# A change to a kernel

A Trainium2 kernel in Tile for eight cores. Each change is traced through the code before it is run; then its result is given, and at the end why.

## The inputs

From the reference program:

~~~python
kernel_name = 'mk_macaron_d1_jaxref_r4_5dcc6d'
~~~

The reference program's inputs, by name, type and shape, before any split over the cores:

~~~text
L0_attn_x: bfloat16 [2, 2048, 256]
L0_attn_Wq: bfloat16 [256, 256]
L0_attn_bq: bfloat16 [256]
L0_attn_Wk: bfloat16 [256, 256]
L0_attn_bk: bfloat16 [256]
L0_attn_Wv: bfloat16 [256, 256]
L0_attn_bv: bfloat16 [256]
L0_attn_Wo: bfloat16 [256, 256]
L0_attn_bo: bfloat16 [256]
L0_ffn_router_w: bfloat16 [4, 256]
L0_ffn_rn_g: bfloat16 [256]
L0_ffn_rn_b: bfloat16 [256]
L0_ffn_w1: bfloat16 [4, 256, 512]
L0_ffn_ln_g: bfloat16 [4, 512]
L0_ffn_ln_b: bfloat16 [4, 512]
L0_ffn_w2: bfloat16 [4, 512, 256]
L0_ffn_on_g: bfloat16 [256]
L0_ffn_on_b: bfloat16 [256]
~~~

## The kernel

This version passes the check below.

~~~python
import numpy as np
import ml_dtypes
from contextlib import ExitStack
import concourse.bass as bass
import concourse.tile as tile
from concourse import mybir
from concourse.libnrt import TRN2_NUM_CORES_PER_NODE, PhysicalAddress, get_dma_mask_from_physical, logical_to_physical_core_id
BF = mybir.dt.bfloat16
F32 = mybir.dt.float32
AF = mybir.ActivationFunctionType
ALU = mybir.AluOpType
AX = mybir.AxisListType
P = 128
D = 256
E = 4
HF = 512
NT = 4
EPS = 1e-5
def input_shard_spec():
    return {"L0_attn_x": ("core_a", ("core_b", "hbm"), None)}
N_ENG = 8
def _route(logical, node):
    phys = logical_to_physical_core_id(logical, node, trn_type="TRN2")
    rank = logical % 8
    root = logical_to_physical_core_id(logical - rank, node, trn_type="TRN2")
    legal = get_dma_mask_from_physical(phys, root)
    eng = [e for e in range(16) if legal >> e & 1][:N_ENG]
    assert len(eng) == N_ENG, (len(eng), phys, root)
    pa = PhysicalAddress.from_phys(root)
    return phys, (rank, pa.rid, pa.pnc, sum(1 << e for e in eng))
def _routes():
    tables = [dict(_route(lg, node) for lg in range(TRN2_NUM_CORES_PER_NODE)) for node in range(2)]
    same = tables[0] == tables[1]
    n = TRN2_NUM_CORES_PER_NODE * (1 if same else 2)
    def pick(arm):
        return tables[0 if same else arm.node_id_4 & 1][arm.pa.phys]
    return n, pick
def _consts():
    ident = np.eye(P)
    causal = (np.arange(P)[:, None] <= np.arange(P)[None, :]).astype(np.float64)
    blk = (np.arange(P)[:, None] // 16 == np.arange(P)[None, :] // 16).astype(np.float64)
    e0 = np.zeros((P, P))
    e0[0, :] = 1.0
    rt = (np.arange(P)[:, None] % 16 == np.arange(16)[None, :]).astype(np.float64)
    c = np.concatenate([ident, causal, blk, e0, rt], axis=1)
    return c.astype(ml_dtypes.bfloat16)
def _prefix_tables():
    out = np.zeros((8, P, P))
    for me in range(8):
        for r in range(8):
            if r // 4 == me // 4 and r < me:
                for n in range(16):
                    out[me, r * 16 + n, n::16] = 1.0
    return out.astype(ml_dtypes.bfloat16)
def kernel(tc, ins, outs):
    nc = tc.nc
    out = outs[0]
    x_d = ins["L0_attn_x"]
    consts_d = nc.inline_tensor(_consts(), name="consts")
    pref_d = nc.inline_tensor(_prefix_tables(), name="prefix")
    nc.scalar.preload_act_table_set("natural_log_exp_and_others")
    with ExitStack() as ctx:
        cp = ctx.enter_context(tc.tile_pool(name="cp", bufs=1))
        wk = ctx.enter_context(tc.tile_pool(name="wk", bufs=2))
        ps = ctx.enter_context(tc.tile_pool(name="ps", bufs=1, space=bass.MemoryType.PSUM))
        def bank(tag):
            return ps.tile([P, 512], F32, tag=tag, name=tag, bufs={"m": 4, "o": 2, "y": 2}[tag])
        def tbank(tag):
            return bank(tag)[:].bitcast(BF)
        pinned = [False]
        def mm(*args, **kw):
            i = nc.tensor.matmul(*args, **kw)
            if pinned[0]:
                tc.keep_in_program_order(i)
        def tr(*args, **kw):
            i = nc.tensor.transpose(*args, **kw)
            if pinned[0]:
                tc.keep_in_program_order(i)
        xb = cp.tile([P, NT, D], BF, name="xb")
        nc.sync.dma_start(out=xb[:], in_=x_d[0].rearrange("(t p) d -> p t d", p=P))
        cst = cp.tile([P, 4 * P + 16], BF, name="cst")
        nc.scalar.dma_start(out=cst[:], in_=consts_d[:, :])
        ident, causal, blk, e0 = (cst[:, i * P:(i + 1) * P] for i in range(4))
        rt = cst[:, 512:528]
        prm = cp.tile([16, P], BF, name="prm")
        nc.scalar.dma_start(out=prm[0:8], in_=ins["L0_ffn_router_w"].rearrange("e (k p) -> (e k) p", p=P))
        bt = cp.tile([P, HF], BF, name="bt")
        for e in range(E):
            nc.scalar.dma_start(out=bt[32 * e:32 * e + 1], in_=ins["L0_ffn_ln_b"][e:e + 1])
        w1 = cp.tile([P, E, 2, HF], BF, name="w1")
        for e in range(2):
            nc.sync.dma_start(out=w1[:, e], in_=ins["L0_ffn_w1"][e].rearrange("(k p) h -> p k h", p=P))
        nc.sync.dma_start(out=w1[:, 2:4].rearrange("p e k h -> p (e k) h"), in_=ins["L0_ffn_w1"][2:4].rearrange("e (k p) h -> p (e k) h", p=P))
        nc.gpsimd.dma_start(out=prm[8:10], in_=ins["L0_ffn_rn_g"].rearrange("(k p) -> k p", p=P))
        nc.gpsimd.dma_start(out=prm[10:12], in_=ins["L0_ffn_rn_b"].rearrange("(k p) -> k p", p=P))
        nc.gpsimd.dma_start(out=prm[12:14], in_=ins["L0_attn_bq"].rearrange("(k p) -> k p", p=P))
        nc.gpsimd.dma_start(out=prm[14:16], in_=ins["L0_attn_bk"].rearrange("(k p) -> k p", p=P))
        gb = cp.tile([P, E, HF], BF, name="gb")
        nc.sync.dma_start(out=gb[:].rearrange("p e h -> p (e h)"), in_=ins["L0_ffn_ln_g"].rearrange("e h -> (e h)").partition_broadcast(P))
        w2 = cp.tile([P, E, 4, D], BF, name="w2")
        nc.sync.dma_start(out=w2[:].rearrange("p e c d -> p (e c) d"), in_=ins["L0_ffn_w2"].rearrange("e (c p) d -> p (e c) d", p=P))
        ong = cp.tile([P, D], BF, name="ong")
        onb = cp.tile([P, D], BF, name="onb")
        bob = cp.tile([P, D], BF, name="bob")
        nc.sync.dma_start(out=ong[:], in_=ins["L0_ffn_on_g"][:].partition_broadcast(P))
        nc.sync.dma_start(out=onb[:], in_=ins["L0_ffn_on_b"][:].partition_broadcast(P))
        nc.sync.dma_start(out=bob[:], in_=ins["L0_attn_bo"][:].partition_broadcast(P))
        wat = cp.tile([P, 4, 2, D], BF, name="wat")
        for i, n in enumerate(("Wk", "Wv", "Wq", "Wo")):
            nc.sync.dma_start(out=wat[:, i], in_=ins["L0_attn_" + n].rearrange("(o p) d -> p o d", p=P))
        kvb = cp.tile([P, 512], BF, name="kvb")
        nc.sync.dma_start(out=kvb[:, 0:256], in_=ins["L0_attn_bk"][:].partition_broadcast(P))
        nc.sync.dma_start(out=kvb[:, 256:512], in_=ins["L0_attn_bv"][:].partition_broadcast(P))
        pid = nc.sync.partition_id()
        rw = cp.tile([P, P], BF, name="rw")
        nc.sync.dma_start(out=rw[:], in_=pref_d[bass.ds(pid, 1), :, :].rearrange("o p f -> (o p) f"))
        eps_t = cp.tile([P, 1], F32, name="eps_t")
        nc.vector.memset(eps_t[:], EPS)
        ones = cp.tile([P, 1], BF, name="ones")
        nc.vector.memset(ones[:], 1.0)
        rneg = cp.tile([P, E, P], BF, name="rneg")
        amat = cp.tile([P, E, P], BF, name="amat")
        nc.vector.memset(rneg[:], 0.0)
        for e in range(E):
            nc.vector.memset(rneg[32 * e:32 * e + 1, e], -1.0)
        stdt = cp.tile([P, 4, 2, P], BF, name="stdt")
        nc.vector.memset(stdt[:].rearrange("p a j q -> p (a j q)"), 0.0)
        onef = cp.tile([P, P], F32, name="onef")
        nc.vector.memset(onef[:], 1.0 / D)
        thr = cp.tile([P, 4, 4], F32, name="thr")
        nc.gpsimd.memset(thr[:], 0.0)
        for i in range(1, 4):
            nc.gpsimd.memset(thr[:, i, 0:i], 1e-37)
        def rsqrt(dst, src, scale=1.0):
            n = src.shape[-1]
            ln = wk.tile([P, n], F32, tag="ln%d" % n, name="ln", bufs=3)
            nc.scalar.activation(out=ln[:], in_=src, func=AF.Ln, bias=eps_t[:], scale=scale)
            nc.scalar.activation(out=dst, in_=ln[:], func=AF.Exp, scale=-0.5)
        def ln_a(src, hf):
            ts = [2 * hf, 2 * hf + 1]
            st = wk.tile([P, 2, 6], F32, tag="st", name="st")
            mv = wk.tile([P, 2, 2], F32, tag="mv", name="mv")
            r1 = wk.tile([P, 2], F32, tag="r1", name="r1")
            for j, t in enumerate(ts):
                nc.vector.bn_stats(out=st[:, j], in_=src[:, t])
                nc.vector.bn_aggr(out=mv[:, j], in_=st[:, j])
            rsqrt(r1[:], mv[:, :, 1])
            h = wk.tile([P, 2, D], BF, tag="h", name="h")
            for j, t in enumerate(ts):
                nc.vector.tensor_scalar(out=h[:, j], in0=src[:, t], scalar1=mv[:, j, 0:1], scalar2=r1[:, j:j + 1], op0=ALU.subtract, op1=ALU.mult)
            return h, mv, r1
        def ln_b(h):
            hT = wk.tile([P, 2, 256], BF, tag="hT", name="hT")
            tp = tbank("m")
            for j in range(2):
                for k in range(2):
                    tr(tp[:, k * 256 + j * P:k * 256 + (j + 1) * P], h[:, j, k * P:(k + 1) * P], ident)
            nc.scalar.copy(out=hT[:].rearrange("p a b -> p (a b)"), in_=tp[:, 0:512])
            return hT
        def ln_ratio(mv, r1):
            u = wk.tile([P, 2], F32, tag="u", name="u")
            ratio = wk.tile([P, 2], F32, tag="ratio", name="ratio")
            nc.vector.tensor_tensor(out=u[:], in0=mv[:, :, 1], in1=r1[:], op=ALU.mult)
            nc.vector.tensor_tensor(out=u[:], in0=u[:], in1=r1[:], op=ALU.mult)
            rsqrt(ratio[:], u[:])
            return ratio
        def gather(cc, hf, x3, allx, outv):
            sl = slice(2 * hf, 2 * hf + 2)
            n_arms, arms = _routes()
            for arm in tc.SwitchCoreId([mybir.EngineType.Pool, mybir.EngineType.SP], n=n_arms):
                rank, rid, pnc, mask = arms(arm)
                if rank == 0:
                    cc.wait_entry_barrier(synchronizes=[allx[:, :, sl]])
                    nc.sync.dma_start(out=outv[:, 0, sl], in_=x3[:, sl])
                    cc.wait_inc(cc.sems[hf], 7 * N_ENG, acquire=[allx[:, 1:8, sl]])
                    for t in range(2 * hf, 2 * hf + 2):
                        nc.sync.dma_start(out=outv[:, 1:8, t], in_=allx[:, 1:8, t])
                else:
                    cc.remote_dma(allx[:, rank, sl], x3[:, sl], remote_sem=cc.sems[hf], pid=pnc, routing_id=rid, dma_engine_mask=mask)
        w1c = cp.tile([P, E, 2, HF], BF, name="w1c")
        msum = cp.tile([P, E, 2], F32, name="msum")
        mneg = cp.tile([P, E, 2], F32, name="mneg")
        def centre(e):
            for k in range(2):
                if (e, k) in ((0, 0), (2, 0), (3, 0)):
                    nc.vector.tensor_reduce(out=msum[:, e, k:k + 1], in_=w1[:, e, k], axis=AX.X, op=ALU.add)
                else:
                    junk = wk.tile([P, HF], BF, tag="junk", name="junk")
                    nc.scalar.activation(out=junk[:], in_=w1[:, e, k], func=AF.Copy, accum_out=msum[:, e, k:k + 1])
            nc.vector.tensor_scalar(out=mneg[:, e], in0=msum[:, e], scalar1=-1.0 / HF, scalar2=None, op0=ALU.mult)
            for k in range(2):
                if e < 2:
                    nc.vector.tensor_scalar(out=w1c[:, e, k], in0=w1[:, e, k], scalar1=mneg[:, e, k:k + 1], scalar2=None, op0=ALU.add)
                else:
                    nc.gpsimd.tensor_scalar(out=w1c[:, e, k], in0=w1[:, e, k], scalar1=mneg[:, e, k:k + 1], scalar2=1.0, op0=ALU.add, op1=ALU.mult)
        w1g = cp.tile([P, E, 2, HF], BF, name="w1g")
        gram = cp.tile([P, E, 3, P], BF, name="gram")
        w1ts = {}
        def prep_t(e):
            w1t = wk.tile([P, 4, 2, P], BF, tag="w1t", name="w1t", bufs=3)
            w1ts[e] = w1t
            tp = tbank("y")
            for c in range(4):
                for k in range(2):
                    tr(tp[:, (c * 2 + k) * P:(c * 2 + k + 1) * P], w1c[:, e, k, c * P:(c + 1) * P], ident)
            nc.scalar.copy(out=w1t[:].rearrange("p c k f -> p (c k f)"), in_=tp[:, 0:1024])
        def prep_g(e):
            w1t = w1ts[e]
            ga = bank("m")
            for c in range(4):
                mm(ga[:, 0:256], lhsT=w1t[:, c, 1], rhs=w1t[:, c].rearrange("p k f -> p (k f)"), start=(c == 0), stop=(c == 3))
            for c in range(4):
                mm(ga[:, 256:384], lhsT=w1t[:, c, 0], rhs=w1t[:, c, 0], start=(c == 0), stop=(c == 3))
            nc.scalar.copy(out=gram[:, e, 1:3].rearrange("p a f -> p (a f)"), in_=ga[:, 128:384])
            nc.scalar.activation(out=gram[:, e, 0], in_=ga[:, 0:128], func=AF.Copy, scale=2.0)
        def prep_w(e):
            for k in range(2):
                wp = bank("m")
                if k == 0:
                    mm(wp[:], lhsT=amat[:, e], rhs=w1c[:, e, 0], start=True, stop=True)
                else:
                    mm(wp[:], lhsT=rneg[:, e], rhs=w1c[:, e, 0], start=True, stop=False)
                    mm(wp[:], lhsT=ident, rhs=w1c[:, e, 1], start=False, stop=True)
                nc.vector.tensor_tensor(out=w1g[:, e, k], in0=wp[:], in1=gb[:, e], op=ALU.mult)
            row = slice(32 * e, 32 * e + 1)
            nc.gpsimd.tensor_copy(out=w1g[row, e, 0], in_=bt[row])
        zero = cp.tile([P, 512], BF, name="zero")
        nc.vector.memset(zero[:], 0.0)
        for i in range(14):
            mm(bank("m")[:], lhsT=zero[:, 0:P], rhs=zero[:], start=True, stop=True)
        def spread(hT, eng):
            hx = wk.tile([P, E, 256], BF, tag="hx", name="hx")
            eng.tensor_copy(out=hx[:], in_=hT[:, 0:1].to_broadcast([P, E, 256]))
            return hx
        h0 = ln_a(xb, 0)
        centre(0)
        hT0 = ln_b(h0[0])
        prep_t(0)
        par = cp.tile([P, 2], F32, name="par")
        nc.vector.tensor_tensor(out=amat[:], in0=rneg[:], in1=ident.unsqueeze(1).to_broadcast([P, E, P]), op=ALU.add)
        hx0 = spread(hT0, nc.vector)
        h1 = ln_a(xb, 1)
        centre(1)
        prep_g(0)
        hT1 = ln_b(h1[0])
        hx1 = spread(hT1, nc.vector)
        centre(2)
        prep_t(1)
        centre(3)
        nc.vector.tensor_reduce(out=par[:], in_=blk.rearrange("p (g j f) -> p j g f", j=2, f=16), axis=AX.XY, op=ALU.max)
        ln1 = [(hT0, hx0, lambda: ln_ratio(h0[1], h0[2]), h0[2]), (hT1, hx1, lambda: ln_ratio(h1[1], h1[2]), h1[2])]
        cb = whl = xT = ong5 = onb5 = bqkf = bkp = None
        def params():
            nonlocal cb, whl, xT, ong5, onb5, bqkf, bkp
            prt = tbank("o")
            tr(prt[:, 0:16], prm[:], ident[0:16, 0:16])
            prf = cp.tile([P, 16], F32, name="prf")
            nc.vector.tensor_copy(out=prf[:], in_=prt[:, 0:16])
            prb = cp.tile([P, 12], BF, name="prb")
            nc.vector.tensor_copy(out=prb[:], in_=prf[:, 0:12])
            wrf = prf[:, 0:8].rearrange("p (e k) -> p k e", k=2)
            wrb = prb[:, 0:8].rearrange("p (e k) -> p k e", k=2)
            rnb = prb[:, 10:12]
            bqkf = prf[:, 12:16].rearrange("p (a k) -> p a k", k=2)
            wg = cp.tile([P, 2, E], F32, name="wg")
            for k in range(2):
                nc.vector.tensor_scalar(out=wg[:, k], in0=wrf[:, k], scalar1=prf[:, 8 + k:9 + k], scalar2=None, op0=ALU.mult)
            cb_ps = bank("o")
            for k in range(2):
                mm(cb_ps[:, 0:4], lhsT=rnb[:, k:k + 1].to_broadcast([P, P]), rhs=wrb[:, k], start=(k == 0), stop=(k == 1))
            for k in range(2):
                mm(cb_ps[:, 4:8], lhsT=onef[:], rhs=wg[:, k], start=(k == 0), stop=(k == 1))
            cb = cp.tile([P, 8], F32, name="cb")
            nc.vector.tensor_copy(out=cb[:], in_=cb_ps[:, 0:8])
            wgc = cp.tile([P, 2, E], F32, name="wgc")
            nc.vector.tensor_tensor(out=wgc[:], in0=wg[:], in1=cb[:, 4:8].unsqueeze(1).to_broadcast([P, 2, E]), op=ALU.subtract)
            whl = cp.tile([P, 2, 2, E], BF, name="whl")
            nc.vector.tensor_copy(out=whl[:, 0], in_=wgc[:])
            nc.vector.tensor_tensor(out=whl[:, 1], in0=wgc[:], in1=whl[:, 0], op=ALU.subtract)
            xT = cp.tile([P, 2, 512], BF, name="xT")
            tp = tbank("m")
            for t in range(NT):
                for k in range(2):
                    tr(tp[:, k * 512 + t * P:k * 512 + (t + 1) * P], xb[:, t, k * P:(k + 1) * P], ident)
            nc.scalar.copy(out=xT[:].rearrange("p a b -> p (a b)"), in_=tp[:, 0:1024])
            ong5 = cp.tile([P, D], F32, name="ong5")
            onb5 = cp.tile([P, D], F32, name="onb5")
            nc.gpsimd.tensor_scalar(out=ong5[:], in0=ong[:], scalar1=0.5, scalar2=0.0, op0=ALU.mult, op1=ALU.add)
            nc.gpsimd.tensor_scalar(out=onb5[:], in0=onb[:], scalar1=0.5, scalar2=0.0, op0=ALU.mult, op1=ALU.add)
            bkp = cp.tile([P, 2], F32, name="bkp")
        def ffn(get_ln, src_b5, done, first, flush=None, hooks={}):
            hx, aas, gts, lns, accs, grs, vps = {}, {}, {}, {}, {}, {}, {}
            def quad(hf, e):
                hT = lns[hf][0]
                up = bank("m")
                mm(up[:, 0:256], lhsT=gram[:, e, 2], rhs=hT[:, 0], start=True, stop=False)
                mm(up[:, 0:256], lhsT=gram[:, e, 0], rhs=hT[:, 1], start=False, stop=True)
                mm(up[:, 256:512], lhsT=gram[:, e, 1], rhs=hT[:, 1], start=True, stop=True)
                tt = wk.tile([P, 2, 256], BF, tag="tt", name="tt", bufs=4)
                nc.vector.tensor_tensor(out=tt[:].rearrange("p k f -> p (k f)"), in0=up[:], in1=hT[:].rearrange("p k f -> p (k f)"), op=ALU.mult)
                if hf not in vps:
                    vps[hf] = bank("o")
                for j in range(2):
                    for k in range(2):
                        mm(vps[hf][:, j * 4 + e:j * 4 + e + 1], lhsT=tt[:, k, j * P:(j + 1) * P], rhs=ones[:], start=(k == 0), stop=(k == 1))
            def std(hf):
                ph = hf if first else 2 + hf
                ln = wk.tile([P, 8], F32, tag="lns", name="lns")
                nc.scalar.activation(out=ln[:], in_=vps[hf][:, 0:8], func=AF.Ln, bias=eps_t[:], scale=1.0 / HF)
                nc.scalar.activation(out=stdt[:, ph].rearrange("p j (e q) -> p j e q", q=32)[:, :, :, 0], in_=ln[:].rearrange("p (j e) -> p j e", j=2), func=AF.Exp, scale=0.5)
                sp = tbank("m")
                for j in range(2):
                    tr(sp[:, j * P:(j + 1) * P], stdt[:, ph, j], ident)
                for e in range(E):
                    row = slice(32 * e, 32 * e + 1)
                    if e % 2:
                        nc.vector.tensor_copy(out=hx[hf][row, e], in_=sp[row, 0:256])
                    else:
                        nc.scalar.copy(out=hx[hf][row, e], in_=sp[row, 0:256])
                gr = wk.tile([P, 2, E], F32, tag="gr", name="gr")
                nc.scalar.activation(out=gr[:].rearrange("p j e -> p (j e)"), in_=ln[:], func=AF.Exp, scale=-0.5)
                grs[hf] = gr
            def scales(hf):
                nc.vector.tensor_tensor(out=grs[hf][:], in0=grs[hf][:], in1=gts[hf][:], op=ALU.mult)
            def w1_part(u):
                hf, e = divmod(u, 4)
                hT = lns[hf][0]
                a = wk.tile([P, 4, 256], BF, tag="a", name="a", bufs=4)
                aas[u] = a
                for b in range(2):
                    hid = bank("m")
                    for cc in range(2):
                        c = 2 * b + cc
                        mm(hid[:, cc * 256:(cc + 1) * 256], lhsT=w1g[:, e, 1, c * P:(c + 1) * P], rhs=hT[:, 1], start=True, stop=False)
                        mm(hid[:, cc * 256:(cc + 1) * 256], lhsT=w1g[:, e, 0, c * P:(c + 1) * P], rhs=hx[hf][:, e], start=False, stop=True)
                    dst = a[:, 2 * b:2 * b + 2].rearrange("p c f -> p (c f)")
                    if b == 0:
                        nc.scalar.activation(out=dst, in_=hid[:], func=AF.Relu)
                    else:
                        nc.vector.tensor_scalar(out=dst, in0=hid[:], scalar1=0.0, scalar2=None, op0=ALU.max)
            def router(hf):
                hT, _, get_ratio, r1 = lns[hf]
                ratio = get_ratio()
                lgp = bank("y")
                for j in range(2):
                    n = 0
                    for k in range(2):
                        lhs = xT[:, k, (2 * hf + j) * P:(2 * hf + j + 1) * P] if first else hT[:, k, j * P:(j + 1) * P]
                        for s in range(2):
                            mm(lgp[:, j * 4:(j + 1) * 4], lhsT=lhs, rhs=whl[:, s, k], start=(n == 0), stop=(n == 3))
                            n += 1
                if first:
                    rr = wk.tile([P, 2], F32, tag="rr", name="rr")
                    nc.vector.tensor_tensor(out=rr[:], in0=ratio[:], in1=r1[:], op=ALU.mult)
                else:
                    rr = ratio
                lg = wk.tile([P, 2, E], F32, tag="lg", name="lg")
                nc.vector.tensor_tensor(out=lg[:], in0=lgp[:, 0:8].rearrange("p (t e) -> p t e", e=4), in1=rr[:].unsqueeze(2).to_broadcast([P, 2, E]), op=ALU.mult)
                nc.vector.tensor_tensor(out=lg[:], in0=lg[:], in1=cb[:, 0:4].unsqueeze(1).to_broadcast([P, 2, E]), op=ALU.add)
                mx = wk.tile([P, 2], F32, tag="mx", name="mx")
                nc.vector.tensor_reduce(out=mx[:], in_=lg[:], axis=AX.X, op=ALU.max)
                nc.vector.tensor_tensor(out=lg[:], in0=lg[:], in1=mx[:].unsqueeze(2).to_broadcast([P, 2, E]), op=ALU.subtract)
                ex = wk.tile([P, 2, E], F32, tag="ex", name="ex")
                nc.scalar.activation(out=ex[:], in_=lg[:], func=AF.Exp)
                df = wk.tile([P, 2, 4, 4], F32, tag="df", name="df")
                for j in range(2):
                    nc.vector.tensor_tensor(out=df[:, j], in0=lg[:, j].unsqueeze(2).to_broadcast([P, 4, 4]), in1=lg[:, j].unsqueeze(1).to_broadcast([P, 4, 4]), op=ALU.subtract)
                nc.vector.tensor_tensor(out=df[:], in0=df[:], in1=thr[:].unsqueeze(1).to_broadcast([P, 2, 4, 4]), op=ALU.is_ge)
                wins = wk.tile([P, 2, E], F32, tag="wins", name="wins")
                nc.vector.tensor_reduce(out=wins[:], in_=df[:], axis=AX.X, op=ALU.add)
                zs = wk.tile([P, 2], F32, tag="zs", name="zs")
                nc.vector.tensor_reduce(out=zs[:], in_=ex[:], axis=AX.X, op=ALU.add)
                gt = wk.tile([P, 2, E], F32, tag="gt", name="gt")
                nc.vector.scalar_tensor_tensor(out=gt[:], in0=wins[:], scalar=2.5, in1=ex[:], op0=ALU.is_ge, op1=ALU.mult)
                s2 = wk.tile([P, 2], F32, tag="s2", name="s2")
                nc.vector.tensor_reduce(out=s2[:], in_=gt[:], axis=AX.X, op=ALU.add)
                nc.vector.scalar_tensor_tensor(out=s2[:], in0=zs[:], scalar=1e-8, in1=s2[:], op0=ALU.mult, op1=ALU.add)
                nc.vector.reciprocal(out=s2[:], in_=s2[:])
                nc.vector.tensor_tensor(out=gt[:], in0=gt[:], in1=s2[:].unsqueeze(2).to_broadcast([P, 2, E]), op=ALU.mult)
                gts[hf] = gt
            def w2_part(u):
                hf, e = divmod(u, 4)
                if e == 0:
                    accs[hf] = wk.tile([P, 2, D], F32, tag="acc", name="acc")
                acc, gt, a = accs[hf], grs[hf], aas[u]
                ob = bank("o")
                os_ = [ob[:, 0:256], ob[:, 256:512]]
                for j in range(2):
                    for c in range(4):
                        mm(os_[j], lhsT=a[:, c, j * P:(j + 1) * P], rhs=w2[:, e, c], start=(c == 0), stop=(c == 3))
                for j in range(2):
                    if e == 0:
                        nc.scalar.activation(out=acc[:, j], in_=os_[j], func=AF.Copy, scale=gt[:, j, e:e + 1])
                    elif e < 3 and u != 6:
                        tmp = wk.tile([P, D], F32, tag="tmp", name="tmp", bufs=4)
                        nc.scalar.activation(out=tmp[:], in_=os_[j], func=AF.Copy, scale=gt[:, j, e:e + 1])
                        nc.gpsimd.tensor_tensor(out=acc[:, j], in0=tmp[:], in1=acc[:, j], op=ALU.add)
                    else:
                        nc.vector.scalar_tensor_tensor(out=acc[:, j], in0=os_[j], scalar=gt[:, j, e:e + 1], in1=acc[:, j], op0=ALU.mult, op1=ALU.add)
                if e == 3:
                    st = wk.tile([P, 2, 6], F32, tag="st", name="st")
                    mv = wk.tile([P, 2, 2], F32, tag="mv", name="mv")
                    r1 = wk.tile([P, 2], F32, tag="r1o", name="r1o")
                    for j in range(2):
                        nc.vector.bn_stats(out=st[:, j], in_=acc[:, j])
                        nc.vector.bn_aggr(out=mv[:, j], in_=st[:, j])
                    rsqrt(r1[:], mv[:, :, 1])
                    for j in range(2):
                        nc.vector.scalar_tensor_tensor(out=acc[:, j], in0=acc[:, j], scalar=mv[:, j, 0:1], in1=ong5[:], op0=ALU.subtract, op1=ALU.mult)
                        done(2 * hf + j, acc[:, j], r1[:, j:j + 1], src_b5)
                    flush(hf)
            pinned[0] = False
            lns[0] = get_ln(0)
            hx[0] = lns[0][1]
            if first:
                lns[1] = get_ln(1)
                hx[1] = lns[1][1]
                for e in range(E):
                    quad(0, e)
                    quad(1, e)
                    if e < 3:
                        prep_g(e + 1)
                    if e < 2:
                        prep_t(e + 2)
                        prep_w(e)
                std(0)
                w1_part(0)
                std(1)
                params()
                nc.vector.tensor_scalar(out=bkp[:], in0=bqkf[:, 1], scalar1=par[:, 1:2], scalar2=None, op0=ALU.mult)
                router(0)
                scales(0)
                prep_w(2)
                w1_part(1)
                router(1)
                scales(1)
                prep_w(3)
            else:
                for e in range(3):
                    quad(0, e)
                lns[1] = get_ln(1)
                hx[1] = lns[1][1]
                quad(0, 3)
                quad(1, 0)
                std(0)
                quad(1, 1)
                w1_part(0)
                quad(1, 2)
                router(0)
                scales(0)
                quad(1, 3)
                w1_part(1)
                std(1)
                router(1)
                scales(1)
            pinned[0] = True
            for u in range(8):
                if u + 2 < 8:
                    w1_part(u + 2)
                w2_part(u)
                if u in hooks:
                    for f in hooks[u]:
                        f()
        x0b = cp.tile([P, NT, D], F32, name="x0b")
        x1 = cp.tile([P, NT, D], F32, name="x1")
        x1o = cp.tile([P, NT, D], F32, name="x1o")
        def base1():
            for t in range(NT):
                nc.gpsimd.tensor_tensor(out=x0b[:, t], in0=xb[:, t], in1=onb5[:], op=ALU.add)
        def done1(t, acc, r1, b5):
            if r1 is None:
                nc.gpsimd.tensor_tensor(out=x1[:, t], in0=acc, in1=b5[:, t], op=ALU.add)
            else:
                nc.vector.scalar_tensor_tensor(out=x1[:, t], in0=acc, scalar=r1, in1=b5[:, t], op0=ALU.mult, op1=ALU.add)
        ve = cp.tile([P, NT, 2, 8, 2, 16], BF, name="ve")
        nc.gpsimd.memset(ve[:], 0.0)
        wt = cp.tile([P, 2, 4, D], BF, name="wt")
        def attn_weights():
            for ic in range(2):
                tp = tbank("m")
                for i in range(4):
                    for oc in range(2):
                        tr(tp[:, (i * 2 + oc) * P:(i * 2 + oc + 1) * P], wat[:, i, oc, ic * P:(ic + 1) * P], ident)
                nc.scalar.copy(out=wt[:, ic].rearrange("p i d -> p (i d)"), in_=tp[:, 0:1024])
        kv = cp.tile([P, NT, 512], BF, name="kv")
        qT = cp.tile([P, 2, 512], BF, name="qT")
        kT = cp.tile([P, 2, 2, 512], BF, name="kT")
        pfx = cp.tile([P, NT + 1, 2, P], BF, name="pfx")
        mine = cp.tile([16, D], BF, name="mine")
        every = cp.tile([P, D], BF, name="every")
        yT = cp.tile([P, 2, 512], BF, name="yT")
        mp = cp.tile([P, 2, D], BF, name="mp")
        pfxT = cp.tile([P, 2, 2, P], BF, name="pfxT")
        blk2 = blk.unsqueeze(1).to_broadcast([P, 2, P])
        hTs = {}
        lna = {}
        def attn_lna(hf):
            lna[hf] = ln_a(x1, hf)[0]
        def attn_lnb(hf):
            hTs[hf] = ln_b(lna[hf])
        def attn_kv(hf):
            hT = hTs[hf]
            for j in range(2):
                t = 2 * hf + j
                pt = bank("m")
                for k in range(2):
                    mm(pt[:], lhsT=hT[:, k, j * P:(j + 1) * P], rhs=wt[:, k, 0:2].rearrange("p i d -> p (i d)"), start=(k == 0), stop=(hf == 1 and k == 1))
                if hf == 0:
                    mm(pt[:], lhsT=e0, rhs=kvb[:], start=False, stop=True)
                    nc.scalar.copy(out=kv[:, t], in_=pt[:])
                else:
                    nc.vector.tensor_tensor(out=kv[:, t], in0=pt[:], in1=kvb[:], op=ALU.add)
                vv = kv[:, t, 256:512].rearrange("p (g j f) -> p g j f", j=2, f=16)
                for jj in range(2):
                    nc.gpsimd.tensor_copy(out=ve[:, t, jj, :, jj], in_=vv[:, :, jj])
            if hf == 1:
                sp = bank("m")
                for c in range(2):
                    for t in range(NT):
                        mm(sp[:, c * P:(c + 1) * P], lhsT=kv[:, t, 256 + c * P:256 + (c + 1) * P], rhs=kv[:, t, c * P:(c + 1) * P], start=(t == 0), stop=(t == NT - 1))
                nc.vector.tensor_tensor(out=pfxT[:, 1], in0=sp[:, 0:256].rearrange("p (c f) -> p c f", c=2), in1=blk2, op=ALU.mult)
                cps = bank("m")
                mm(cps[0:16, 0:256], lhsT=rt, rhs=pfxT[:, 1].rearrange("p c f -> p (c f)"), start=True, stop=True)
                nc.vector.tensor_copy(out=mine[:], in_=cps[0:16, 0:256])
                inc = cc.remote_dma_broadcast_einops(every[:], mine[:], remote_sem=recv, repeat="R p f -> S (R p) f")
                cc.wait_inc(recv, inc, acquire=[every[:]])
        def attn_qk(hf):
            hT = hTs[hf]
            tok = slice(hf * 256, (hf + 1) * 256)
            pq = bank("m")
            pk = bank("m")
            for c in range(2):
                for k in range(2):
                    mm(pq[:, c * 256:(c + 1) * 256], lhsT=wt[:, k, 2, c * P:(c + 1) * P], rhs=hT[:, k], start=(k == 0), stop=(k == 1))
            for c in range(2):
                nc.scalar.activation(out=qT[:, c, tok], in_=pq[:, c * 256:(c + 1) * 256], func=AF.Identity, bias=bqkf[:, 0, c:c + 1], scale=1.0)
            for c in range(2):
                for k in range(2):
                    mm(pk[:, c * 256:(c + 1) * 256], lhsT=wt[:, k, 0, c * P:(c + 1) * P], rhs=hT[:, k], start=(k == 0), stop=(k == 1))
            for c in range(2):
                nc.scalar.activation(out=kT[:, c, 1, tok], in_=pk[:, c * 256:(c + 1) * 256], func=AF.Identity, bias=bkp[:, c:c + 1], scale=par[:, 1:2])
            for c in range(2):
                nc.vector.tensor_scalar(out=kT[:, c, 0, tok], in0=pk[:, c * 256:(c + 1) * 256], scalar1=bqkf[:, 1, c:c + 1], scalar2=par[:, 0:1], op0=ALU.add, op1=ALU.mult)
            for n in ((1, 2) if hf == 0 else (3,)):
                sp = bank("m")
                for c in range(2):
                    for t in range(n):
                        mm(sp[:, c * P:(c + 1) * P], lhsT=kv[:, t, c * P:(c + 1) * P], rhs=kv[:, t, 256 + c * P:256 + (c + 1) * P], start=(t == 0), stop=(t == n - 1))
                nc.vector.tensor_tensor(out=pfx[:, n], in0=sp[:, 0:256].rearrange("p (c f) -> p c f", c=2), in1=blk2, op=ALU.mult)
        ams = {}
        def attn_scores(t):
            tok = slice(t * P, (t + 1) * P)
            scs = [bank("m" if g < 2 else "oy"[t % 2]) for g in range(4)]
            for c in range(2):
                for j in range(2):
                    for g in range(4):
                        rows = slice(g * 32, (g + 1) * 32)
                        mm(scs[g][:, (c * 2 + j) * P:(c * 2 + j + 1) * P], lhsT=kT[rows, c, j, tok], rhs=qT[rows, c, tok], start=True, stop=True)
            for g in (2, 0, 3, 1):
                am = wk.tile([P, 4, P], BF, tag="am%d" % g, name="am")
                ams[t, g] = am
                if g < 2:
                    nc.vector.tensor_tensor(out=am[:], in0=scs[g][:].rearrange("p (a f) -> p a f", a=4), in1=causal.unsqueeze(1).to_broadcast([P, 4, P]), op=ALU.mult)
                else:
                    nc.scalar.copy(out=am[:].rearrange("p a f -> p (a f)"), in_=scs[g][:])
                    nc.gpsimd.affine_select(out=am[:], in_=am[:], pattern=[[0, 4], [1, P]], compare_op=ALU.is_ge, fill=0.0, base=0, channel_multiplier=-1)
        def attn_y(t):
            tok = slice(t * P, (t + 1) * P)
            yp = bank("y")
            if t:
                for c in range(2):
                    mm(yp[:, c * P:(c + 1) * P], lhsT=pfx[:, t, c], rhs=qT[:, c, tok], start=(c == 0), stop=False, skip_group_check=True)
            for c in range(2):
                for j in range(2):
                    for g in range(4):
                        rows = slice(g * 32, (g + 1) * 32)
                        mm(yp[rows, c * P:(c + 1) * P], lhsT=ve[:, t, j, c * 4 + g].rearrange("p j f -> p (j f)"), rhs=ams[t, g][:, c * 2 + j], start=(t == 0 and c == 0 and j == 0), stop=(c == 1 and j == 1), skip_group_check=True)
            nc.scalar.copy(out=yT[:, :, tok], in_=yp[:, 0:256].rearrange("p (c f) -> p c f", c=2))
        def attn_out(hf):
            pt = bank("y")
            for j in range(2):
                t = 2 * hf + j
                sl = slice(j * D, (j + 1) * D)
                for c in range(2):
                    mm(pt[:, sl], lhsT=yT[:, c, t * P:(t + 1) * P], rhs=wt[:, c, 3], start=(c == 0), stop=False)
                mm(pt[:, sl], lhsT=e0, rhs=bob[:], start=False, stop=True)
            ts = slice(2 * hf, 2 * hf + 2)
            nc.vector.tensor_tensor(out=x1o[:, ts].rearrange("p t d -> p (t d)"), in0=pt[:], in1=x1[:, ts].rearrange("p t d -> p (t d)"), op=ALU.add)
        with tc.collective(replica_groups=[list(range(8))], shared_outs=[every[:]], sems=1) as cc:
            (recv,) = cc.sems
            ffn(lambda hf: ln1[hf], x0b, done1, True, attn_lna, {0: [attn_weights, base1]})
            attn_lnb(0)
            attn_kv(0)
            attn_qk(0)
            attn_scores(0)
            attn_scores(1)
            with tc.high_priority():
                attn_lnb(1)
                attn_kv(1)
            attn_qk(1)
            attn_y(0)
            attn_y(1)
        attn_scores(2)
        attn_out(0)
        attn_scores(3)
        attn_y(2)
        attn_y(3)
        attn_out(1)
        x2 = cp.tile([P, NT, D], F32, name="x2")
        x2b = cp.tile([P, NT, D], F32, name="x2b")
        gps = bank("m")
        mm(gps[:, 0:256], lhsT=rw[:], rhs=every[:], start=True, stop=True)
        nc.vector.tensor_tensor(out=pfxT[:, 0], in0=gps[:, 0:256].rearrange("p (c f) -> p c f", c=2), in1=blk2, op=ALU.mult)
        mps = [bank("o"), bank("o")]
        for c in range(2):
            mm(mps[c][:, 0:D], lhsT=pfxT[:, 0, c], rhs=wt[:, c, 3], start=True, stop=True)
        nc.scalar.copy(out=mp[:, 0], in_=mps[0][:, 0:D])
        nc.vector.tensor_copy(out=mp[:, 1], in_=mps[1][:, 0:D])
        lnx = {}
        for hf in range(2):
            for j in range(2):
                pt = bank("m")
                t = 2 * hf + j
                for c in range(2):
                    mm(pt[:, j * D:(j + 1) * D], lhsT=qT[:, c, t * P:(t + 1) * P], rhs=mp[:, c], start=(c == 0), stop=(c == 1))
                nc.vector.tensor_tensor(out=x2[:, t], in0=pt[:, j * D:(j + 1) * D], in1=x1o[:, t], op=ALU.add)
            lnx[hf] = ln_a(x2, hf)
        def ln2(hf):
            h, mv, r1 = lnx[hf]
            hT = ln_b(h)
            return hT, spread(hT, nc.gpsimd if hf else nc.vector), lambda: ln_ratio(mv, r1), r1
        def base2():
            for t in range(NT):
                nc.gpsimd.tensor_tensor(out=x2b[:, t], in0=x2[:, t], in1=onb5[:], op=ALU.add)
        x3 = cp.tile([P, NT, D], BF, name="x3")
        def done2(t, acc, r1, b5):
            if r1 is None:
                nc.gpsimd.tensor_tensor(out=x3[:, t], in0=acc, in1=b5[:, t], op=ALU.add)
            else:
                nc.vector.scalar_tensor_tensor(out=x3[:, t], in0=acc, scalar=r1, in1=b5[:, t], op0=ALU.mult, op1=ALU.add)
        allx = cp.tile([P, 8, NT, D], BF, name="allx")
        outv = out.rearrange("b s d -> (b s) d").rearrange("(r t p) d -> p r t d", p=P, t=NT)
        with tc.collective(replica_groups=[list(range(8))], shared_outs=[allx[:]], sems=2) as cc:
            ffn(ln2, x2b, done2, False, lambda hf: gather(cc, hf, x3, allx, outv), {0: [base2]})
~~~

## The check

Each version is built for the chip and then run in the instruction-level simulator with its race detector on. The run must end, and the outputs must be finite and agree with the reference within bounds. A version can fail by a data race, a semaphore race, a deadlock, NaN or inf, wrong values, a read of memory that it has not written, or a refusal by the build. The simulator fills memory that was never written with NaN and refuses most reads of bytes that still belong to an earlier tile. Tile gives a tile its slot at its first write; tiles of one tag take their slots in the order in which the code first writes them, while other ready work may be reordered; a deadlock over slots is found when the kernel is built. The race detector takes semaphore waits and drains, with what follows from them, as order. Queue order serves between TensorE's matmuls and transposes, except in the row-tile case below; on another engine it does not order a compute instruction's write after an earlier compute instruction's read, whatever the distance. It also counts as data races, when nothing orders them, two engines on one PSUM bank and 32-partition quadrant, reads included; two matmuls from different row tiles of one tiling mode into one bank and quadrant; and two Pool instructions in which different Q7 cores both read or both write the same 16 partitions, the cores being counted from each operand's start partition. A wait on an engine's compute instruction covers its earlier compute instructions. Most reads of SBUF or PSUM bytes last written under another tensor's name are refused, padding included.

## Change 1, to the kernel above

~~~diff
--- before.py
+++ after.py
@@ -249,65 +249,81 @@
         centre(3)
         nc.vector.tensor_reduce(out=par[:], in_=blk.rearrange("p (g j f) -> p j g f", j=2, f=16), axis=AX.XY, op=ALU.max)
         ln1 = [(hT0, hx0, lambda: ln_ratio(h0[1], h0[2]), h0[2]), (hT1, hx1, lambda: ln_ratio(h1[1], h1[2]), h1[2])]
-        cb = whl = xT = ong5 = onb5 = bqkf = bkp = None
-        def params():
-            nonlocal cb, whl, xT, ong5, onb5, bqkf, bkp
-            prt = tbank("o")
-            tr(prt[:, 0:16], prm[:], ident[0:16, 0:16])
-            prf = cp.tile([P, 16], F32, name="prf")
-            nc.vector.tensor_copy(out=prf[:], in_=prt[:, 0:16])
-            prb = cp.tile([P, 12], BF, name="prb")
-            nc.vector.tensor_copy(out=prb[:], in_=prf[:, 0:12])
-            wrf = prf[:, 0:8].rearrange("p (e k) -> p k e", k=2)
-            wrb = prb[:, 0:8].rearrange("p (e k) -> p k e", k=2)
-            rnb = prb[:, 10:12]
-            bqkf = prf[:, 12:16].rearrange("p (a k) -> p a k", k=2)
-            wg = cp.tile([P, 2, E], F32, name="wg")
-            for k in range(2):
-                nc.vector.tensor_scalar(out=wg[:, k], in0=wrf[:, k], scalar1=prf[:, 8 + k:9 + k], scalar2=None, op0=ALU.mult)
-            cb_ps = bank("o")
-            for k in range(2):
-                mm(cb_ps[:, 0:4], lhsT=rnb[:, k:k + 1].to_broadcast([P, P]), rhs=wrb[:, k], start=(k == 0), stop=(k == 1))
-            for k in range(2):
-                mm(cb_ps[:, 4:8], lhsT=onef[:], rhs=wg[:, k], start=(k == 0), stop=(k == 1))
-            cb = cp.tile([P, 8], F32, name="cb")
-            nc.vector.tensor_copy(out=cb[:], in_=cb_ps[:, 0:8])
-            wgc = cp.tile([P, 2, E], F32, name="wgc")
-            nc.vector.tensor_tensor(out=wgc[:], in0=wg[:], in1=cb[:, 4:8].unsqueeze(1).to_broadcast([P, 2, E]), op=ALU.subtract)
-            whl = cp.tile([P, 2, 2, E], BF, name="whl")
-            nc.vector.tensor_copy(out=whl[:, 0], in_=wgc[:])
-            nc.vector.tensor_tensor(out=whl[:, 1], in0=wgc[:], in1=whl[:, 0], op=ALU.subtract)
-            xT = cp.tile([P, 2, 512], BF, name="xT")
-            tp = tbank("m")
+        prf = cp.tile([P, 16], F32, name="prf")
+        prb = cp.tile([P, 12], BF, name="prb")
+        wrf = prf[:, 0:8].rearrange("p (e k) -> p k e", k=2)
+        wrb = prb[:, 0:8].rearrange("p (e k) -> p k e", k=2)
+        rnb = prb[:, 10:12]
+        bqkf = prf[:, 12:16].rearrange("p (a k) -> p a k", k=2)
+        wg = cp.tile([P, 2, E], F32, name="wg")
+        cb = cp.tile([P, 8], F32, name="cb")
+        wgc = cp.tile([P, 2, E], F32, name="wgc")
+        whl = cp.tile([P, 2, 2, E], BF, name="whl")
+        bkp = cp.tile([P, 2], F32, name="bkp")
+        xT = cp.tile([P, 2, 512], BF, name="xT")
+        ong5 = cp.tile([P, D], F32, name="ong5")
+        onb5 = cp.tile([P, D], F32, name="onb5")
+        def params(i):
+            if i == 0:
+                prt = tbank("y")
+                tr(prt[:, 0:16], prm[:], ident[0:16, 0:16])
+                nc.vector.tensor_copy(out=prf[:], in_=prt[:, 0:16])
+                nc.vector.tensor_copy(out=prb[:], in_=prf[:, 0:12])
+                for k in range(2):
+                    nc.vector.tensor_scalar(out=wg[:, k], in0=wrf[:, k], scalar1=prf[:, 8 + k:9 + k], scalar2=None, op0=ALU.mult)
+                nc.vector.tensor_scalar(out=bkp[:], in0=bqkf[:, 1], scalar1=par[:, 1:2], scalar2=None, op0=ALU.mult)
+                nc.gpsimd.tensor_scalar(out=ong5[:], in0=ong[:], scalar1=0.5, scalar2=0.0, op0=ALU.mult, op1=ALU.add)
+                nc.gpsimd.tensor_scalar(out=onb5[:], in0=onb[:], scalar1=0.5, scalar2=0.0, op0=ALU.mult, op1=ALU.add)
+            if i == 1:
+                cb_ps = bank("y")
+                for k in range(2):
+                    mm(cb_ps[:, 0:4], lhsT=rnb[:, k:k + 1].to_broadcast([P, P]), rhs=wrb[:, k], start=(k == 0), stop=(k == 1))
+                for k in range(2):
+                    mm(cb_ps[:, 4:8], lhsT=onef[:], rhs=wg[:, k], start=(k == 0), stop=(k == 1))
+                nc.vector.tensor_copy(out=cb[:], in_=cb_ps[:, 0:8])
+                nc.vector.tensor_tensor(out=wgc[:], in0=wg[:], in1=cb[:, 4:8].unsqueeze(1).to_broadcast([P, 2, E]), op=ALU.subtract)
+                nc.vector.tensor_copy(out=whl[:, 0], in_=wgc[:])
+                nc.vector.tensor_tensor(out=whl[:, 1], in0=wgc[:], in1=whl[:, 0], op=ALU.subtract)
+            if i == 2:
+                tp = tbank("m")
+                for t in range(NT):
+                    for k in range(2):
+                        tr(tp[:, k * 512 + t * P:k * 512 + (t + 1) * P], xb[:, t, k * P:(k + 1) * P], ident)
+                nc.scalar.copy(out=xT[:].rearrange("p a b -> p (a b)"), in_=tp[:, 0:1024])
+        x0b = cp.tile([P, NT, D], F32, name="x0b")
+        def base1():
             for t in range(NT):
-                for k in range(2):
-                    tr(tp[:, k * 512 + t * P:k * 512 + (t + 1) * P], xb[:, t, k * P:(k + 1) * P], ident)
-            nc.scalar.copy(out=xT[:].rearrange("p a b -> p (a b)"), in_=tp[:, 0:1024])
-            ong5 = cp.tile([P, D], F32, name="ong5")
-            onb5 = cp.tile([P, D], F32, name="onb5")
-            nc.gpsimd.tensor_scalar(out=ong5[:], in0=ong[:], scalar1=0.5, scalar2=0.0, op0=ALU.mult, op1=ALU.add)
-            nc.gpsimd.tensor_scalar(out=onb5[:], in0=onb[:], scalar1=0.5, scalar2=0.0, op0=ALU.mult, op1=ALU.add)
-            bkp = cp.tile([P, 2], F32, name="bkp")
-        def ffn(get_ln, src_b5, done, first, flush=None, hooks={}):
+                nc.gpsimd.tensor_tensor(out=x0b[:, t], in0=xb[:, t], in1=onb5[:], op=ALU.add)
+        def ffn(get_ln, src_b5, done, first, flush=None, hooks=[]):
             hx, aas, gts, lns, accs, grs, vps = {}, {}, {}, {}, {}, {}, {}
-            def quad(hf, e):
+            tts = {}
+            def quad_u(hf, e):
                 hT = lns[hf][0]
                 up = bank("m")
                 mm(up[:, 0:256], lhsT=gram[:, e, 2], rhs=hT[:, 0], start=True, stop=False)
                 mm(up[:, 0:256], lhsT=gram[:, e, 0], rhs=hT[:, 1], start=False, stop=True)
                 mm(up[:, 256:512], lhsT=gram[:, e, 1], rhs=hT[:, 1], start=True, stop=True)
-                tt = wk.tile([P, 2, 256], BF, tag="tt", name="tt", bufs=4)
-                nc.vector.tensor_tensor(out=tt[:].rearrange("p k f -> p (k f)"), in0=up[:], in1=hT[:].rearrange("p k f -> p (k f)"), op=ALU.mult)
+                tts[hf, e] = wk.tile([P, 2, 256], BF, tag="tt", name="tt", bufs=4)
+                nc.vector.tensor_tensor(out=tts[hf, e][:].rearrange("p k f -> p (k f)"), in0=up[:], in1=hT[:].rearrange("p k f -> p (k f)"), op=ALU.mult)
+            def quad_o(hf, e):
                 if hf not in vps:
-                    vps[hf] = bank("o")
+                    vps[hf] = bank("y" if hf else "o")
                 for j in range(2):
                     for k in range(2):
-                        mm(vps[hf][:, j * 4 + e:j * 4 + e + 1], lhsT=tt[:, k, j * P:(j + 1) * P], rhs=ones[:], start=(k == 0), stop=(k == 1))
-            def std(hf):
+                        mm(vps[hf][:, j * 4 + e:j * 4 + e + 1], lhsT=tts[hf, e][:, k, j * P:(j + 1) * P], rhs=ones[:], start=(k == 0), stop=(k == 1))
+            def quad(hf, e):
+                quad_u(hf, e)
+                quad_o(hf, e)
+            def std_a(hf):
                 ph = hf if first else 2 + hf
                 ln = wk.tile([P, 8], F32, tag="lns", name="lns")
                 nc.scalar.activation(out=ln[:], in_=vps[hf][:, 0:8], func=AF.Ln, bias=eps_t[:], scale=1.0 / HF)
                 nc.scalar.activation(out=stdt[:, ph].rearrange("p j (e q) -> p j e q", q=32)[:, :, :, 0], in_=ln[:].rearrange("p (j e) -> p j e", j=2), func=AF.Exp, scale=0.5)
+                gr = wk.tile([P, 2, E], F32, tag="gr", name="gr")
+                nc.scalar.activation(out=gr[:].rearrange("p j e -> p (j e)"), in_=ln[:], func=AF.Exp, scale=-0.5)
+                grs[hf] = gr
+            def std_b(hf):
+                ph = hf if first else 2 + hf
                 sp = tbank("m")
                 for j in range(2):
                     tr(sp[:, j * P:(j + 1) * P], stdt[:, ph, j], ident)
@@ -317,9 +333,6 @@
                         nc.vector.tensor_copy(out=hx[hf][row, e], in_=sp[row, 0:256])
                     else:
                         nc.scalar.copy(out=hx[hf][row, e], in_=sp[row, 0:256])
-                gr = wk.tile([P, 2, E], F32, tag="gr", name="gr")
-                nc.scalar.activation(out=gr[:].rearrange("p j e -> p (j e)"), in_=ln[:], func=AF.Exp, scale=-0.5)
-                grs[hf] = gr
             def scales(hf):
                 nc.vector.tensor_tensor(out=grs[hf][:], in0=grs[hf][:], in1=gts[hf][:], op=ALU.mult)
             def w1_part(u):
@@ -417,56 +430,61 @@
                 hx[1] = lns[1][1]
                 for e in range(E):
                     quad(0, e)
-                    quad(1, e)
                     if e < 3:
                         prep_g(e + 1)
+                        params(e)
                     if e < 2:
                         prep_t(e + 2)
                         prep_w(e)
-                std(0)
-                w1_part(0)
-                std(1)
-                params()
-                nc.vector.tensor_scalar(out=bkp[:], in0=bqkf[:, 1], scalar1=par[:, 1:2], scalar2=None, op0=ALU.mult)
+                std_a(0)
+                base1()
+                prep_w(2)
+                std_b(0)
                 router(0)
                 scales(0)
-                prep_w(2)
-                w1_part(1)
+                prep_w(3)
                 router(1)
-                scales(1)
-                prep_w(3)
             else:
                 for e in range(3):
                     quad(0, e)
                 lns[1] = get_ln(1)
                 hx[1] = lns[1][1]
                 quad(0, 3)
-                quad(1, 0)
-                std(0)
-                quad(1, 1)
-                w1_part(0)
-                quad(1, 2)
+                std_a(0)
+                std_b(0)
                 router(0)
                 scales(0)
-                quad(1, 3)
-                w1_part(1)
-                std(1)
+            pinned[0] = True
+            w1_part(0)
+            quad_u(1, 0)
+            quad_u(1, 1)
+            w1_part(1)
+            quad_o(1, 0)
+            quad_o(1, 1)
+            quad_u(1, 2)
+            w2_part(0)
+            quad_u(1, 3)
+            w1_part(2)
+            quad_o(1, 2)
+            quad_o(1, 3)
+            std_a(1)
+            w2_part(1)
+            std_b(1)
+            w1_part(3)
+            if not first:
                 router(1)
-                scales(1)
-            pinned[0] = True
-            for u in range(8):
-                if u + 2 < 8:
-                    w1_part(u + 2)
+            scales(1)
+            w2_part(2)
+            for f in hooks:
+                f()
+            w1_part(4)
+            w2_part(3)
+            for u in range(4, 8):
+                if u + 1 < 8:
+                    w1_part(u + 1)
                 w2_part(u)
-                if u in hooks:
-                    for f in hooks[u]:
-                        f()
-        x0b = cp.tile([P, NT, D], F32, name="x0b")
         x1 = cp.tile([P, NT, D], F32, name="x1")
         x1o = cp.tile([P, NT, D], F32, name="x1o")
-        def base1():
-            for t in range(NT):
-                nc.gpsimd.tensor_tensor(out=x0b[:, t], in0=xb[:, t], in1=onb5[:], op=ALU.add)
         def done1(t, acc, r1, b5):
             if r1 is None:
                 nc.gpsimd.tensor_tensor(out=x1[:, t], in0=acc, in1=b5[:, t], op=ALU.add)
@@ -541,6 +559,7 @@
                 nc.scalar.activation(out=kT[:, c, 1, tok], in_=pk[:, c * 256:(c + 1) * 256], func=AF.Identity, bias=bkp[:, c:c + 1], scale=par[:, 1:2])
             for c in range(2):
                 nc.vector.tensor_scalar(out=kT[:, c, 0, tok], in0=pk[:, c * 256:(c + 1) * 256], scalar1=bqkf[:, 1, c:c + 1], scalar2=par[:, 0:1], op0=ALU.add, op1=ALU.mult)
+        def attn_state(hf):
             for n in ((1, 2) if hf == 0 else (3,)):
                 sp = bank("m")
                 for c in range(2):
@@ -588,29 +607,31 @@
             nc.vector.tensor_tensor(out=x1o[:, ts].rearrange("p t d -> p (t d)"), in0=pt[:], in1=x1[:, ts].rearrange("p t d -> p (t d)"), op=ALU.add)
         with tc.collective(replica_groups=[list(range(8))], shared_outs=[every[:]], sems=1) as cc:
             (recv,) = cc.sems
-            ffn(lambda hf: ln1[hf], x0b, done1, True, attn_lna, {0: [attn_weights, base1]})
+            ffn(lambda hf: ln1[hf], x0b, done1, True, attn_lna, [attn_weights])
             attn_lnb(0)
             attn_kv(0)
             attn_qk(0)
             attn_scores(0)
-            attn_scores(1)
             with tc.high_priority():
                 attn_lnb(1)
                 attn_kv(1)
+            attn_scores(1)
+            attn_state(0)
             attn_qk(1)
             attn_y(0)
             attn_y(1)
         attn_scores(2)
+        attn_state(1)
+        attn_scores(3)
         attn_out(0)
-        attn_scores(3)
         attn_y(2)
         attn_y(3)
-        attn_out(1)
         x2 = cp.tile([P, NT, D], F32, name="x2")
         x2b = cp.tile([P, NT, D], F32, name="x2b")
         gps = bank("m")
         mm(gps[:, 0:256], lhsT=rw[:], rhs=every[:], start=True, stop=True)
         nc.vector.tensor_tensor(out=pfxT[:, 0], in0=gps[:, 0:256].rearrange("p (c f) -> p c f", c=2), in1=blk2, op=ALU.mult)
+        attn_out(1)
         mps = [bank("o"), bank("o")]
         for c in range(2):
             mm(mps[c][:, 0:D], lhsT=pfxT[:, 0, c], rhs=wt[:, c, 3], start=True, stop=True)
@@ -641,4 +662,4 @@
         allx = cp.tile([P, 8, NT, D], BF, name="allx")
         outv = out.rearrange("b s d -> (b s) d").rearrange("(r t p) d -> p r t d", p=P, t=NT)
         with tc.collective(replica_groups=[list(range(8))], shared_outs=[allx[:]], sems=2) as cc:
-            ffn(ln2, x2b, done2, False, lambda hf: gather(cc, hf, x3, allx, outv), {0: [base2]})
+            ffn(ln2, x2b, done2, False, lambda hf: gather(cc, hf, x3, allx, outv), [base2])
~~~

### Trace

**Step 1. Hunks in order.**
- `params` becomes `params(i)` with three parts. Its cp tiles (`prf`, `prb`, `wg`, `cb`, `wgc`, `whl`, `bkp`, `xT`, `ong5`, `onb5`) are created outside. `prt` and `cb_ps` move from tag `o` to `y`; `x0b` and `base1` move up.
- `quad` splits into `quad_u` (tag `m`, tile `tt`) and `quad_o` (`vps`, tag `o` for half 0, `y` for half 1).
- `std` splits into `std_a` (Ln, Exp, `gr`) and `std_b` (transposes, rows of `hx`).
- The ffn schedule is rewritten; half 1's quads run inside the pinned region, and `hooks` becomes a list.
- `attn_state` is cut out of `attn_qk`.
- `attn_scores(1)`, `attn_scores(3)`, `attn_out(0)` and `attn_out(1)` move.

**Step 2. Names and first writers.** Is any tile read before it is written?
- `params(e)` runs for e = 0, 1, 2 under `if e < 3`. Part 0 writes `prf`, `prb`, `wg`, `bkp`, `ong5`, `onb5`. Part 1 reads `rnb`, `wrb`, `wg` and writes `cb`, `wgc`, `whl`. Part 2 writes `xT`.
- `bkp` reads `par`, whose `tensor_reduce(out=par[:]...)` stands before `ln1`. It also reads `bqkf`, a view of `prf`, after the copy into `prf`.
- `router(0)` reads `xT`, `whl` and `cb` after the loop.
- `base1()` follows `std_a(0)` and reads `onb5` from part 0. `x0b` is read first in `done1`, at `w2_part(3)`.
- `base2` in the second call is a hook after `w2_part(2)`, so `x2b` is also written before `done2` at `w2_part(3)`.
- `wt` comes from `attn_weights` in the same hook place, ahead of `attn_kv(0)`.

All of these close. `std` is called nowhere in the new ffn, and `attn_state` uses only `kv`, `pfx`, `blk2`.

**Step 3. Weight preparation.** Do gram and w1g exist when used? At e=0: `quad(0,0)` uses `gram[0]` from the earlier `prep_g(0)`, then `prep_g(1)`, `params(0)`, `prep_t(2)`, `prep_w(0)`. At e=1: `prep_g(2)`, `params(1)`, `prep_t(3)`, `prep_w(1)`. At e=2: `prep_g(3)`, `params(2)`. At e=3 only `quad(0,3)`. `w1t` has 3 slots; the fourth, in `prep_t(3)`, takes the slot of `w1ts[0]`, read out in `prep_g(0)`. `prep_w(2)` and `prep_w(3)` stand before `w1_part(0)`, hence before `w1_part(2)` and `w1_part(3)`.

**Step 4. The common schedule by hand.** w1 units run 0, 1, 2, 3, 4, then 5, 6, 7 in the loop at u=4, 5, 6. w2 units run 0, 1, 2, 3, then 4 to 7. Each w1 precedes its w2. At most three `a` tiles are live (0, 1, 2 before `w2_part(1)` frees more), against `bufs=4`.
- `w1_part(4)` needs `hx[1]` with its std rows; `std_b(1)` comes before `w1_part(3)`.
- `w2_part(4)` needs scaled `grs[1]`; `scales(1)` precedes `w2_part(2)`. Its `gts[1]` comes from `router(1)`, before the pinned part in the first call and after `w1_part(3)` in the second.
- `w1_part(0)` needs rows in `hx[0]`; `std_b(0)` precedes it in both branches.

**Step 5. Tag `o` and tag `y`.** Can two slots lock up?
- `o`: `vps[0]` is read by `std_a(0)` before `w2_part(0)` takes one. Later each w2 takes one and ACT or DVE empties it.
- `y`, first call: `prep_t(0)`, `prep_t(1)`, `prt`, `prep_t(2)`, `cb_ps`, `prep_t(3)`, two routers' `lgp`, then `vps[1]`. Each but the last is emptied by reads that need nothing later of this tag. `vps[1]` is held from `quad_o(1,0)` to `std_a(1)`, and nothing else of `y` is first written between.
- `y`, second call: `router(0)`, `vps[1]`, then `router(1)` after `std_a(1)`.

No cycle appears here.

**Step 6. Tag `m` under the pinned PE order.** The order is `w1_part(0)` (2 banks), `quad_u(1,0)`, `quad_u(1,1)`, then `w1_part(1)` (2 banks) reusing the first two. Those are emptied by Relu on ACT and max on DVE into `a`, which has free slots. The quad banks empty into `tt`; four tiles (1,0) to (1,3) have four slots. Half 0's `tt` were released by `quad(0,e)`, whose matmuls are coded earlier. Can a `tt` wait for a matmul pinned behind it? `quad_u(1,3)` is the fourth tile of that half, so no slot beyond the earlier ones is asked for.

**Step 7. Accumulation bits in the new banks.** `vps[1]` holds column groups, each two matmuls with `start=(k == 0)`. The next start clears bits of the bank; does that spoil an open group? The page on PSUM in the Trainium skill states that a `first_mm` clears bits and not data, so finished columns keep their values, and each pair is issued without another between. `cb_ps` has columns 0:4 finished before 4:8 starts. No other engine touches `vps[1]` until `std_a(1)`, after all 16 matmuls, so there is no collision.

**Step 8. Small rotating tiles.** `mv` and `r1` have two slots and are held by the lambdas for `ln_ratio`. Second call: `lnx[0]` and `lnx[1]` hold both; `router(1)` reads the second before `w2_part(3)` creates a new `mv`. First call: both routers run earlier still. `lns`, `gr` and `gt` have two tiles per call, one per half; those of the first call are finished. `h`, `hT` and `hx` keep the former order of creation, and `hTs[1]` is last read in `attn_qk(1)`.

**Step 9. Attention reorder.**
- `pfx[1]` and `pfx[2]` come from `attn_state(0)`, before `attn_y(1)`; `pfx[3]` from `attn_state(1)`, before `attn_y(3)`. `attn_state(1)` reads `kv` for t=0..2, written by then.
- `am` tiles have two slots per g: `attn_scores(2)` needs the release of `ams[0,g]` by `attn_y(0)`, coded before it; `attn_scores(3)` that of `ams[1,g]` by `attn_y(1)`, also before.
- `y` order: scores(1) twice, `attn_y(0)`, `attn_y(1)`, scores(3) twice, `attn_out(0)`, `attn_y(2)`, `attn_y(3)`, `attn_out(1)`. Scores(3) empties by ACT into `am`, freed by `attn_y(1)`, so `attn_out(0)` gets a bank.
- `x1o[2:4]` from `attn_out(1)` is read in the `x2` loop, which follows.

Row tiles: each `scs[g]` is its own tile, so four row tiles write four banks. A reused bank is separated by its reader.

**Step 10. Exchange.** `remote_dma_broadcast_einops` and its wait now come before `attn_scores(1)`. Does a send depend on something behind the wait? `mine` needs `pfxT[:, 1]`, `kv` and `rt` only, so every core can send before waiting. `gps` still reads `every` after the acquire. The gather is unchanged, and `x3` is written by `done2` before each `flush`.

**Step 11. Pool and operands.** `base1` reads `onb5` on full partitions, so the same cores write and read. `prt` and `cb_ps` are read by DVE only, never by Pool. Dtypes and shapes are those of the removed lines.

**Step 12. Weighing.** No fault was met. The riskiest new access is `vps[1]` in a `y` bank held open across pinned units; it is closed by `std_a(1)` standing before the next `y` user, `router(1)`, and by four `tt` slots. What remains is a slot cycle through the scheduler's choices on other engines, for which no line speaks. The forecast is a pass.

Verdict before the run: it passes the check (chance of passing: 83 in 100).

### Result

The version passed the check.

## Why change 1 passed

A near version read memory that it had not written, or went out of bounds:

~~~text
concourse.bass_interp.WorkerFailure: Worker process crashed during simulation: 1 (exit code 1), 2 (exit code 1), 3 (exit code 1), 4 (exit code 1), 5 (exit code 1), 6 (exit code 1), 7 (exit code 1), 8 (exit code 1)
Worker 1 raised RuntimeError: Attempt to read data for sbuf tensor x2b_1234 (id: 169) accessed memory that's uninitialized
(The other workers' errors are in this exception's `raised`, and on stderr.)
~~~

From that version to this one:

~~~diff
--- before.py
+++ after.py
@@ -476,8 +476,8 @@
             scales(1)
             w2_part(2)
+            for f in hooks:
+                f()
             w1_part(4)
             w2_part(3)
-            for f in hooks:
-                f()
             for u in range(4, 8):
                 if u + 1 < 8:
~~~

The place where the near version breaks is the position of `for f in hooks:` in the rewritten ffn schedule. In the second call the hook list is `[base2]`, the only writer of `x2b`. Its first reader is inside `w2_part(3)`: unit 3 gives e == 3, so `done(2 * hf + j, acc[:, j], r1[:, j:j + 1], src_b5)` runs `done2`, which reads `b5[:, t]`, that is `x2b`, for t = 0 and 1. This version calls the hooks right after `w2_part(2)`, so all four slices `x2b[:, t]` are written in code order before that read, and Tile makes the read wait for the write.

The near version differs only by calling the hooks after `w2_part(3)`. There the read comes first in code order, with no earlier write to depend on, and its message says so: a read of `x2b_1234` "accessed memory that's uninitialized". The rule comes from the code and the message: Tile orders a read after writes that the code places earlier, and the simulator refuses a read such as this one of bytes never written.

The first call was not exposed to this: `base1()` fills `x0b` straight after `std_a(0)`, and its hook, `attn_weights`, writes `wt`, read only from `attn_kv(0)` on.

On a chip. No chip run of this version is shown, and a pass in the simulator leaves that open.

The trace in hindsight. The forecast was right. Step 2 decided it: it placed `base2` after `w2_part(2)` and the first read of `x2b` at `w2_part(3)`, which is the line pair the near version breaks. Step 12 ranked `vps[1]` as the riskiest instead.

Step 4 is false in "At most three `a` tiles are live (0, 1, 2 before `w2_part(1)` frees more)". `w2_part(0)` stands before `w1_part(2)` and consumes unit 0, so in code order at most two units are live, 1 and 2 there; `bufs=4` holds either way.

Step 12 names `router(1)` as the next `y` user after `vps[1]`. That holds in the second call only: in the first call both routers stand before `vps[1]`, as step 5 lists, and the next `y` user is `attn_scores(1)`, which also comes after `std_a(1)`.

The pass settles step 12's doubt about a slot cycle for this build.

To carry over. When work is moved into a hook called at a fixed point of a unit schedule, find the unit whose closing branch first reads what the hook writes, and check that the call stands before that unit in every call of the schedule.
